# A change to a kernel

A Trainium2 kernel in Tile. Each change is traced through the code before it is run; then its result is given, and at the end why.

## The inputs

From the reference program:

~~~python
kernel_name = 'mk_gnn_resnorm_d1_gnn_r8_608c05'
~~~

The reference program's inputs, by name, type and shape:

~~~text
x: float32 [6250, 256]
src: int32 [200000]
dst: int32 [200000]
L0_gnn_W_gc: float32 [256, 256]
L0_gnn_b_gc: float32 [256]
L0_gnn_W_res: float32 [256, 256]
L0_gnn_b_res: float32 [256]
L0_gnn_Wg: float32 [256, 64]
L0_gnn_bg: float32 [64]
L0_gnn_w1: float32 [64, 256, 512]
L0_gnn_b1: float32 [64, 512]
L0_gnn_w2: float32 [64, 512, 256]
L0_gnn_b2: float32 [64, 256]
L0_gnn_gamma: float32 [256]
L0_gnn_beta: float32 [256]
~~~

## The kernel

This version passes the check below. Parts that the changes do not touch are left out, as marked.

~~~python
from contextlib import ExitStack
import concourse.bass as bass
import concourse.tile as tile
from concourse import mybir
from concourse.bass import ds
from concourse.masks import make_identity
from concourse._compat import with_exitstack
F32 = mybir.dt.float32
F32R = mybir.dt.float32r
BF16 = mybir.dt.bfloat16
FP16 = mybir.dt.float16
I32 = mybir.dt.int32
# ... lines 13 to 20 left out
PSUM = bass.MemoryType.PSUM
# ... lines 22 to 26 left out
N = 6250
# ... lines 28 to 36 left out
NGR = 1568
NGU = -(-NE // 128)
WIN = 128
# ... lines 40 to 44 left out
UNIT = 0.25
UNIT_CODE, CLASS_CODE = 13 << 2, 8 << 2
NU = -(-NT // 3)
# ... lines 48 to 61 left out
LEVELS = 64
def _place(r):
    return r + sum(min(r, h) for h in HAVE), 1 + sum(r < h for h in HAVE), next(s for a, s in SIZES if r < a)
SYNCED = mybir.DependencyInfo(mybir.DependencyClass.Sync, mybir.DependencyReason.DATA)
def _node(g):
    return N * min(1.0, g * 128 / NE) ** 2
def _plan():
    def density(g):
        return NE / (2.0 * (N * max(_node(g), 0.5)) ** 0.5)
    def spread(g, k):
        return _node(g + k) - _node(g) + (4.2 * (128.0 * k) ** 0.5 / density(g + k) if k else 0.0)
    def span(g, k):
        return 1.0 + spread(g, k)
# ... lines 75 to 87 stand in the diff
                    n += 1
                if not fits(g, k, w, n):
                    continue
                n = min(n, (OPENING if g == 0 else SECOND if g < 2 * SECOND else NGU) // k)
# ... lines 92 to 97 left out
        dense.append((g, k, w, n))
# ... lines 99 to 101 left out
    while g < NGU:
        k = 1
        while g + k < NGU and span(g, k + 1) <= WIN:
            k += 1
        gather.append((g, k))
        g += k
    return dense, gather
DENSE, GATHER = _plan()
GD = GATHER[0][0]
ND = len(DENSE)
WMAX = max(c[2] for c in DENSE)
NPM = -(-max(c[3] for c in DENSE) // 8) * 8
# ... lines 114 to 120 stand in the diff
BELOW = [max(0, int(_node(c[0]) - MARGIN) // TP) for c in DENSE]
ABOVE = [NT] + [-(-int(_node(c[0]) + WIN + MARGIN) // TP) for c in GATHER[:-1]]
LOW = [b * TP for b in BELOW] + [0] * len(GATHER)
HIGH = [N] * ND + [a * TP - WIN for a in ABOVE[1:]] + [N]
@with_exitstack
def gnn_moe_kernel(ctx, tc, x_in, x_turned, src, dst, bases, nexts, firsts, parts, lasts, runs, W_gc, b_gc, W_res, b_res, Wg, bg, w1, b1, w2, b2,
                   gamma, beta, out):
    nc = tc.nc
    V, S, G, T = nc.vector, nc.scalar, nc.gpsimd, nc.tensor
    def floor_div(o, v, by):
        V.tensor_scalar(o, v, 1.0 / by, 0.5 / by - 0.5, op0=ALU.mult, op1=ALU.add)
        V.tensor_scalar(o, o, MAGIC, MAGIC, op0=ALU.add, op1=ALU.subtract)
    def node_rows(ap, t0, n):
        return ap[t0 * TP:(t0 + n) * TP, :].rearrange("(t p) d -> p t d", p=TP)
# ... lines 135 to 144 left out
    dram = ctx.enter_context(tc.tile_pool(name="dram", bufs=1, space=DRAM))
# ... lines 146 to 148 left out
    x_dram = dram.tile([N, D], F32, name="x_dram")
    mis_dram = dram.tile([128, NGR], F32, name="mis_dram")
    y_dram = dram.tile([2 * N + 128 * COLS, D], F32, name="y_dram")
    const = ctx.enter_context(tc.tile_pool(name="const", bufs=1))
# ... lines 153 to 155 left out
    G.iota(iota_f, pattern=[[1, 128]], base=0, channel_multiplier=0,
           allow_small_or_imprecise_dtypes=True)
    iota_2 = const.tile([128, max(128, NU * WMAX), 2], BF16, name="iota_2")
    V.tensor_copy(iota_2[:, :128, :], iota_f[:, :, None].to_broadcast([128, 128, 2]))
    for a in range(128, NU * WMAX, 128):
        m = min(128, NU * WMAX - a)
        V.tensor_scalar(iota_2[:, a:a + m, :], iota_f[:, :m, None].to_broadcast([128, m, 2]), float(a), None, op0=ALU.add)
    pidx = const.tile([128, 1], F32, name="pidx")
    G.iota(pidx, pattern=[[0, 1]], base=0, channel_multiplier=1,
           allow_small_or_imprecise_dtypes=True)
# ... lines 166 to 170 left out
    with tc.using_default_side("right"):
        keeping = tc.tile_pool(name="keep", bufs=1)
# ... lines 173 to 180 left out
    with tc.tile_pool(name="edges", bufs=1) as ep, \
            tc.tile_pool(name="ps_s", bufs=1, space=PSUM) as ps_s, \
            tc.tile_pool(name="ps_g", bufs=1, space=PSUM) as ps_g, ExitStack() as later:
        srcg = ep.tile([128, NGR - GD], I32, name="srcg")
        nc.scalar.dma_start(out=srcg, in_=src[:, GD:])
        key = ep.tile([128, NQ * PAIRS], BF16, name="key")
        place_in = ep.tile([128, NQ * PAIRS], U16, name="place_in")
        floor_in = ep.tile([128, TP, 2], U16, name="floor_in")
        keyg = ep.tile([128, NGR - GD], FP16, name="keyg")
# ... lines 190 to 195 left out
        s_out = ep.tile([TP, NT], F32, name="s_out")
        some = ep.tile([1, 1], I32, name="some")
# ... lines 198 to 203 left out
                .to_broadcast([128, n // 2, m, 2])
        def hot_pairs(o, t, c0, n, m):
            V.tensor_tensor(o, pairs(t, c0, n, m),
# ... lines 207 to 213 stand in the diff
            to = p + EARLY_P // 2 if p < KEPT - EARLY_P // 2 else p - KEPT + EARLY_P // 2 if p < KEPT else p
            pair_of[p] = ep.tile([TP, 2, 2 * D], F32R, name=f"h{p}", tag=f"h{to}")
        for p in range(KEPT - EARLY_P // 2):
            new_pair(p)
        quad_of = [ep.tile([128, 4, 2, TP], F32, name=f"x{q}", tag=f"h{KEPT + q}", padded_shape=[128, 4, 2, 128])
# ... lines 219 to 223 left out
        def projected(t0, bank, w):
            to = bank[:TP, :].rearrange("p (u d) -> p u d", u=2)
            for u in range(2):
                for k in range(2):
                    T.matmul(to[:, u, :], quad_of[(t0 + u) // 4][:, (t0 + u) % 4, k, :], w[:, k, :], start=(k == 0), stop=(k == 1))
            return to
# ... lines 230 to 234 left out
        with tc.tile_pool(name="late", bufs=1) as lp, tc.tile_pool(name="both", bufs=2) as bp, \
                tc.tile_pool(name="deg", bufs=1) as dp, tc.tile_pool(name="hot", bufs=2) as hp, \
                tc.tile_pool(name="ps_deg", bufs=1, space=PSUM) as ps_deg, \
                tc.tile_pool(name="ps_a", bufs=2, space=PSUM) as ps_a:
            ones = dp.tile([128, NC], F32, name="ones")
            V.memset(ones, 1.0)
            following = lp.tile([128, NGR], F32, name="following", tag="dst")
            hi = lp.tile([128, NGR], F32, name="hi", tag="b")
            zeros = lp.tile([128, D + 2], F32, name="zeros")
            unfit = lp.tile([128, GD], FP16, name="unfit")
            fit = lp.tile([128, NGR - GD], FP16, name="fit")
            kd_all = dp.tile([128, NQ * PAIRS], FP16, name="kd")
            kd, kc = kd_all[:, :GD], key[:, :GD]
            srcf = dp.tile([128, NGR], F32, name="srcf")
            CG, NOW = 56, 64
            HEAD = 3 * CG
# ... lines 251 to 257 left out
            part = dp.tile([128, 2, ND], F32, name="part")
            G.dma_start(out=part, in_=parts.rearrange("p (k c) -> p k c", k=2))
# ... lines 260 to 276 left out
            past = upmost[:, :NGR - GD]
            rows_w = dp.tile([128, 2, ND], F32, name="rows_w")
            a, wides = 0, []
            for c, (g0, k, w, n) in enumerate(DENSE):
                if c == ND - 1 or DENSE[c + 1][2] != w:
                    G.memset(wide[:, DENSE[a][0]:g0 + k * n], float(w - 1))
                    wides.append((DENSE[a][0], g0 + k * n, w))
                    S.activation(rows_w[:, 0, a:c + 1], ones[:, a:c + 1], AF.Copy, scale=float(w - 1))
                    a = c + 1
            S.activation(rows_w[:, 1, :], rows_w[:, 0, :], AF.Copy, scale=-1.0, bias=float(WIDE - 1))
# ... lines 287 to 292 left out
            if GD % PAIRS:
# ... lines 294 to 308 left out
            code = dp.tile([128, NGR], U16, name="code")
            upper = dp.tile([128, NGR], U16, name="upper")
# ... lines 311 to 332 left out
            steps = dp.tile([128, LEVELS, 2], F32, name="steps")
            G.memset(steps[:, :, 0:1], -32.0)
            for a in range(0, LEVELS, 8):
                G.memset(steps[:, a:a + 8, 1:2], (256.0 if a < LEVELS // 2 else -256.0) / (1 << a // 8 % 4))
            G.memset(steps[:, LEVELS // 2 - 1, 1:2], -2.0)
# ... lines 338 to 345 left out
            def windows():
# ... lines 347 to 356 left out
                V.tensor_tensor(pos, part[:, 0, :], first[:, :ND], ALU.subtract)
                G.tensor_tensor(okc, okc, first[:, :ND], ALU.subtract)
                G.tensor_tensor(okc, okc, rows_w[:, 0, :], ALU.add)
                G.tensor_tensor(part[:, 1, :], part[:, 1, :], part[:, 0, :], ALU.subtract)
            def off_parts():
                V.tensor_tensor(away[:, 0, :], part[:, 1, :], rows_w[:, 0, :], ALU.is_gt)
                V.tensor_scalar(away[:, 1, :], part[:, 1, :], 0.0, None, op0=ALU.is_lt)
# ... lines 364 to 384 left out
            def residual(t0):
                pr = projected(t0, ps_a.tile([128, 512], F32, name="pr"), w_res)
                rx = bp.tile([TP, 2, D], F32, name="rx")
                S.copy(rx, pr)
                node_dma(nc.sync, False, rx, node_rows(r_dram, t0, 2))
# ... lines 390 to 396 stand in the diff
                8: lambda: V.tensor_tensor(kd, dstf[:, :GD], base, ALU.subtract),
                10: lambda: V.scalar_tensor_tensor(kc, kd, 0.0, upmost, op0=ALU.max, op1=ALU.min),
                12: lambda: V.tensor_tensor(unfit, kc, kd, ALU.not_equal),
                16: lambda: S.activation(kd, unfit, AF.Copy, accum_out=nmis[:, 0:1]),
                17: lambda: S.activation(mf[:, :GD], unfit, AF.Copy, scale=-4.0 * FAR, bias=4.0 * FAR),
                18: lambda: V.tensor_scalar(past, keyg, 0.0, None, op0=ALU.is_ge),
                20: lambda: V.scalar_tensor_tensor(fit, keyg, float(WIN), past, op0=ALU.is_lt, op1=ALU.mult),
                21: lambda: S.activation(past, fit, AF.Copy, accum_out=nmis[:, 1:2]),
                22: lambda: S.activation(mf[:, GD:], fit, AF.Copy, scale=FAR),
                24: lambda: G.dma_start(out=mis_dram, in_=mf),
# ... lines 407 to 414 stand in the diff
                V.tensor_tensor(hot_row, pairs(code, c0, CG, LEVELS),
                                floors[:, None, :, :].to_broadcast([128, CG // 2, LEVELS, 2]), ALU.max)
                hot_col = hp.tile([128, CG // 2, NT, 2], BF16, name="hot_col")
                V.tensor_tensor(hot_col, pairs(hi_b, c0, CG, NT),
                                tiles_2[:, None, :, :].to_broadcast([128, CG // 2, NT, 2]), ALU.is_equal)
                bytes_of = hot_row.bitcast(FP8).rearrange("p c m (r b) -> p c m r b", r=2)
                if i == 2:
                    split(HEAD, NGR)
# ... lines 423 to 425 left out
                    V.tensor_scalar(past_1, hi_b[:, :NQ * PAIRS], 2.0 * NU, None, op0=ALU.is_ge)
                    V.scalar_tensor_tensor(third, hi_b[:, :NQ * PAIRS], 4.0 * NU, past_1, op0=ALU.is_ge, op1=ALU.add, saturate=False)
                    class_in = upper.bitcast(BF16)[:, :NQ * PAIRS]
                    V.tensor_scalar(class_in, third, float(CLASS_CODE), float((1 << 8) + UNIT_CODE), op0=ALU.mult, op1=ALU.add)
                    V.scalar_tensor_tensor(place_in, lo_t[:, :NQ * PAIRS], 256.0, class_in, op0=ALU.mult, op1=ALU.add)
                    V.scalar_tensor_tensor(past_1, third, -2.0 * NU, hi_b[:, :NQ * PAIRS], op0=ALU.mult, op1=ALU.add)
                    for g, h, w in wides:
                        S.activation(wide[:, g:h], past_1[:, g:h], AF.Copy, scale=0.5 * w)
# ... lines 434 to 440 left out
                if i == 8:
                    G.tensor_tensor(bsum, bsum, bres, ALU.add)
                if i in masks:
# ... lines 444 to 461 stand in the diff
                    nc.scalar.dma_start(out=z_dram[6272:ACW, :], in_=zeros[:ACW - 6272, :])
                if i % 3 == 2 and 5 <= i <= 23:
                    r = (i - 2) // 3 * 7
# ... lines 465 to 469 left out
                if i == 7:
                    S.activation(keyg[:, NGU - GD:], dstf[:, NGU:], AF.Copy)
                if i == NGR // CG - 1:
# ... lines 473 to 478 left out
            V.tensor_mul(rise[:, 1:, :], rise[:, 1:, :], steps[:, :LEVELS - 1, :])
# ... lines 480 to 487 left out
            V.tensor_scalar_max(s_out, pd, 1.0)
            S.activation(s_out, s_out, AF.Sqrt)
            off_windows()
            V.reciprocal(s_out, s_out)
# ... lines 492 to 508 left out
        def ranked(o, tmp, pick, rk, n):
            first = V.tensor_tensor(tmp, pick, rk[:, :, None, :].to_broadcast([TP, n, 2, E]), ALU.mult).ins
            with nc.allow_low_precision(reason="whole numbers up to 124"):
                V.tensor_reduce(o.rearrange("p j t -> p t j"), tmp, AX.X, ALU.add)
            return first
        def add_to_nodes(res, idx):
            G.indirect_dma_start(out=z_dram[:, :], out_offset=bass.IndirectOffsetOnAxis(ap=idx, axis=0),
# ... lines 516 to 522 stand in the diff
            lo_bufs = [hc.tile([128, PAIRS // 2, 128, 2], U16, name=f"lo{i}", bufs=1) for i in range(3)]
            for lo in lo_bufs:
                G.memset(lo[:, :, TP:, :], 0)
                G.memset(lo[:, :, TP:TP + 1, :], UNIT_CODE)
            after = xs.tile([TP, 2, D + 2], F32, name="z")[:, 0, :TP]
            G.tensor_scalar(after, iota_f[:TP, :TP], -1.0, pidx[:TP], op0=ALU.add, op1=ALU.is_equal)
# ... lines 529 to 541 stand in the diff
            NR = 8
            ring = []
            for i in range(NR):
                r = rp.tile([128, 2 * D + 2], F32R, name=f"r{i}")
                G.memset(f32(r[:, 2 * D:2 * D + 1]), 1.0)
                G.memset(f32(r[:, 2 * D + 1:]), 0.0)
                ring.append(r)
            G.memset(words[1], 0)
# ... lines 550 to 552 left out
            def add_rows(pg, r, hot, first, last):
                T.matmul(pg, hot, r[:, D:], start=first, stop=False)
                T.matmul(pg[:, :D], hot, r[:, :D], start=False, stop=last)
            def rows_of(col, name):
                to = rsp.tile([WIN, WIN], F32, name=name)
                V.tensor_scalar(to, iota_f, shift[:, col:col + 1], None, op0=ALU.is_equal)
                return to
            def sums_done(res, c):
                row = nc.values_load(base_i[0:1, c:c + 1], engines=(SP_E,), min_val=0, max_val=N,
# ... lines 562 to 568 stand in the diff
            def halves(t):
                p = t // 2
                ps = early_p[p // 2][:, p % 2] if p < EARLY_P else projected(t - 1, (banks[1], spare_bank)[p % 2], w_gc)
                scaled = p < EARLY_P and p % 2
# ... lines 573 to 578 stand in the diff
                for u in range(2):
                    if scaled:
                        G.tensor_tensor(rows[u][:, D:], ps[:, u, :], f32(rows[u][:, :D]), ALU.subtract)
                    else:
                        V.scalar_tensor_tensor(rows[u][:, D:], ps[:, u, :], s_out[:, t - 1 + u:t + u],
# ... lines 584 to 586 left out
            def steps_of(p):
                if p not in held_rows:
                    return
                rows = held_rows.pop(p)
                bank = ps_c.tile([128, 512], F32, name="pc")[:TP].rearrange("p (u d) -> p u d", u=2)
                for u in range(2):
                    for k in range(2):
                        T.matmul(bank[:, u, :], back, rows[u][:, k * D:(k + 1) * D], start=(k == 0), stop=(k == 1))
                if p not in pair_of:
                    new_pair(p)
                S.copy(pair_of[p][:, :, :D], bank)
                V.tensor_tensor(pair_of[p][:, :, D:], bank, f32(pair_of[p][:, :, :D]), ALU.subtract)
# ... lines 599 to 617 left out
            groups = [(c, j, i) for c, (g0, k, w, n) in enumerate(DENSE) for j in range(n) for i in range(k)]
            hots, los = {}, {}
            row_sums = cp.tile([NU, WIN], F32R, name="row_sums")
            two = cp.tile([NU, 2], F32R, name="two")
            G.memset(f32(two), 1.0)
            def lo_of(q):
                if q < NQ:
                    lo = lo_bufs[q % 3]
                    V.tensor_tensor(lo[:, :, :TP, :], pairs(place_in, q * PAIRS, PAIRS, TP),
                                    floor_in[:, None, :, :].to_broadcast([128, PAIRS // 2, TP, 2]), ALU.max)
                    los[q] = lo.bitcast(WIDE8).rearrange("p c m (r b) -> p c m r b", r=2)
            def hot_of(q):
                if q < NQ:
                    m = NU * max(DENSE[groups[g][0]][2] for g in range(q * PAIRS, min(q * PAIRS + PAIRS, GD)))
                    hots[q] = hc.tile([128, PAIRS // 2, m, 2], BF16, name="hotk", padded_shape=[128, PAIRS // 2, NU * WMAX, 2])
                    hot_pairs(hots[q], key, q * PAIRS, PAIRS, m)
            making = {1: lo_of, 5: hot_of}
            def put_in(to, pc):
                return S.activation(to, pc, AF.Copy, scale=1.0 / UNIT)
            def apart(c, i, t0, t1):
                b, u = t0 // NU, t0 % NU
# ... lines 639 to 677 stand in the diff
                                              skip_runtime_bounds_check_because="clipped to the window")
                        put = put_in(words[c % 2][:, :, 1:w], pc[:, :, 1:])
                        to, had = words[c % 2][:, :, 0:1], words[(c - 1) % 2][:, :, ds(step, 1)]
# ... lines 681 to 702 stand in the diff
                if t % 12 == 7 and 0 <= 4 * (c - 1) + t // 12 <= YR:
                    zero_rows(4 * (c - 1) + t // 12)
                if t == 1:
                    nc.sync.dma_start(out=row_sums.bitcast(I32), in_=words[c % 2][TP:TP + 1, :, :WIN])
                if t == 24:
                    V.tensor_copy(row_sums, row_sums.bitcast(I32))
                if t == 30:
# ... lines 710 to 712 left out
                    S.activation(live["resd"][:, D:], by, AF.Copy, scale=ok)
# ... lines 714 to 720 left out
            def read_right():
# ... lines 722 to 724 left out
                bank = banks[ND % 2]
                T.transpose(bank[:, :128], whole.to_broadcast([128, 128]), ident)
                T.transpose(bank[:, 128:128 + TP], each.to_broadcast([TP, 128]), ident[:TP, :TP])
                V.tensor_reduce(unread, bank[:, :128], AX.X, ALU.add)
                V.tensor_tensor(unread, bank[:, 128:129], unread, ALU.is_equal)
# ... lines 730 to 748 left out
            def x_load(rows_z, rows_r, n):
                z = xs.tile([TP, 2, D + 2], F32, name="z")
                xr = xs.tile([TP, 2, D], F32, name="xr2")
                node_dma(nc.sync, True, z[:, :n, :], rows_z)
                node_dma(nc.sync, True, xr[:, :n, :], rows_r)
                return z, xr
            def x_make(z, xr, n, rows_x):
                s_in = xs.tile([TP, 2], F32, name="s_in")
                def roots():
                    V.tensor_scalar_max(s_in[:, :n], z[:, :n, D], 1.0)
                    S.activation(s_in[:, :n], s_in[:, :n], AF.Sqrt)
                def biased():
                    V.tensor_tensor(xr[:, :n, :], xr[:, :n, :], bsum[:, None, :].to_broadcast([TP, n, D]), ALU.add)
                    V.reciprocal(s_in[:, :n], s_in[:, :n])
                def scaled(u):
                    V.scalar_tensor_tensor(xr[:, u, :], z[:, u, :D], s_in[:, u:u + 1], xr[:, u, :],
                                           op0=ALU.mult, op1=ALU.add)
                    if u == n - 1:
                        node_dma(nc.sync, False, xr[:, :n, :], rows_x)
                return [roots, biased] + [lambda u=u: scaled(u) for u in range(n)]
            def x_turn(bank, xr, n):
                for u in range(n):
                    for k in range(2):
                        T.transpose(bank[:, (2 * u + k) * TP:(2 * u + k + 1) * TP], xr[:, u, k * 128:(k + 1) * 128],
                                    ident[:TP, :TP])
                xT = xs.tile([128, 4 * TP], F32, name="xT", bufs=1)
                S.copy(xT[:, :2 * n * TP], bank[:, :2 * n * TP])
                return xT
            def x_logits(bank, xT, n):
                for u in range(n):
                    for k in range(2):
                        T.matmul(bank[:TP, u * E:(u + 1) * E], xT[:, (2 * u + k) * TP:(2 * u + k + 1) * TP],
                                 wgate[:, k, :], start=(k == 0), stop=(k == 1))
            def x_top(bank, n, to, toi):
# ... lines 783 to 785 left out
                def biased():
                    V.tensor_tensor(logit[:, :n, :], bank[:TP, :n * E].rearrange("p (t e) -> p t e", t=n),
# ... lines 788 to 794 left out
                def copied():
                    V.tensor_copy(to, best[:, :n, :2])
                    V.tensor_copy(toi, besti[:, :n, :2])
                return [biased, largest, places, copied]
            def x_rank(bank, n, toi, ranks, counted, picks):
# ... lines 800 to 803 left out
                turned = bank[:, 128:128 + n * (TP + 1)].rearrange("p (t c) -> p t c", t=n)
                def cast():
                    V.tensor_copy(eb, toi)
                def multiplied():
                    for j in range(2):
                        T.matmul(bank[:TP, :n * E], below_b, pick[:, :, j, :], start=(j == 0), stop=(j == 1))
                    for u in range(n):
                        T.matmul(turned[:, u, :], pick[:, u].rearrange("p j e -> p (j e)"), ident_1, start=True, stop=True)
                def summed():
                    live["ranked"] = ranked(ranks, tmp, pick, bank[:TP, :n * E].rearrange("p (t e) -> p t e", t=n), n)
                def copied():
                    c = S.copy(counted, turned[:, :, TP]).ins
                    tc.add_manual_dep(c, live["ranked"].name, SYNCED, reason="one bank, one engine at a time")
# ... lines 817 to 819 left out
            def x_next(c):
# ... lines 821 to 828 left out
                    return
                live["x"] = (t0, *x_load(node_rows(z_dram, t0, 2), node_rows(r_dram, t0, 2), 2))
            def x_step(c, t):
# ... lines 832 to 844 stand in the diff
                        live["xT"] = (now[0], x_turn(bank, now[2], 2))
                    if c and (c, t) != (ND - 1, 30):
                        x_next(c)
                if u == logits and "xT" in live:
                    x_logits(bank, live["xT"][1], 2)
                if u == tops[0] and "xT" in live:
                    t0 = live.pop("xT")[0]
                    live["steps"] = x_top(bank, 2, top[:, t0:t0 + 2, :], topi[:, t0:t0 + 2, :])
                    live["at_x"] = t0
                if u in tops and live.get("steps"):
                    live["steps"].pop(0)()
                if u == ranks[0] and "at_x" in live:
                    t0 = live.pop("at_x")
                    live["steps"] = x_rank(bank, 2, topi[:, t0:t0 + 2, :], rank_in[:, :, t0:t0 + 2],
                                           count_in[:, t0:t0 + 2], pick_t[:, t0:t0 + 2, :])
# ... lines 860 to 865 stand in the diff
                made_of = 1
                cuts = [0, 9, NU, NU + 9, 2 * NU, 2 * NU + 8, NT]
                def both(t):
# ... lines 869 to 886 stand in the diff
                for c in range(1, ND):
                    g0, k, w, n = DENSE[c]
                    for j in range(n):
                        at = 1 + j * 34 // n if c == 1 else NT * (c - 2) + 35 + j * NT // n
                        for g in range(g0 + j * k, g0 + j * k + k):
                            if g % PAIRS == 0 or g == g0:
                                run = todo.setdefault(at, [])
                            run.append(g)
                def spent(c):
                    if c >= ND:
                        return 13.0, 5.0
                    g0, k, w, n = DENSE[c]
                    return 13.9 + n * k * (0.02 + 0.0071 * w), 5.0 + n * (0.19 + k * (0.105 + 0.0089 * w))
                def step_us(c):
                    te, ve = (0.7 * a + 0.3 * b for a, b in zip(spent(c + 1), spent(c + 2)))
                    return max(te / 0.83, ve / 0.78) / NT
                for c in range(ND):
                    for t in range(NT):
                        for g in todo.get(NT * c + t, []):
                            yield 0.0, lambda g=g: count(g)
                        for at, p in ((41, 0), (43, 1), (46, 2), (48, 3), (51, 4), (54, 5)):
                            d = c + 1 if at < NT else c
                            if t == at % NT and 0 < d < ND:
                                yield 0.0, lambda d=d, p=p: apart(d, p, cuts[p], cuts[p + 1])
                        if c == 0 and made_of <= NT + 1:
                            yield 1.4, lambda t=made_of: both(t)
                            made_of += 2
                            if made_of > NT + 1:
                                yield 0.0, begin_rows
# ... lines 916 to 921 stand in the diff
            rows = [(i, g) for i, (g0, k) in reversed(list(enumerate(GATHER))) for g in range(g0, g0 + k)]
            before_rows = next(i for i, (_, run) in enumerate(work) if run is begin_rows)
            lead = sum(us for us, _ in work[:before_rows]) + LEAD
            every = (sum(us for us, _ in work) - lead - 5.0) / len(rows)
            batch = {}
            def hot_rows(n):
                if n >= len(rows):
                    return
                i, g = rows[n]
                m = min(HB, GATHER[i][0] + GATHER[i][1] - g)
                hot = hg.tile([128, HB, WIN], F32R, name="hot")
# ... lines 933 to 939 stand in the diff
                if g == g0:
                    live["pg"] = ps_g.tile([WIN, D + 2], F32, name="pg", padded_shape=[WIN, 512])
                hot, further = batch.pop(n)
                if further is not None:
                    hot_rows(further)
                top = i == len(GATHER) - 1
                add_rows(live["pg"], ring[n % NR], hot, g == g0, top and g == g0 + k - 1)
# ... lines 947 to 963 left out
            for us, run in work:
                run()
                now += us
                while n < len(rows) and now > max(lead + n * every, held):
                    gather(n)
                    n += 1
                    if n < len(rows) and rows[n][0] != rows[n - 1][0]:
                        held = now + HOLD
# ... lines 972 to 977 left out
            ge = later.enter_context(tc.tile_pool(name="gen", bufs=1))
# ... lines 979 to 988 left out
            with tc.For_i(0, n_groups, 1) as gi:
# ... lines 990 to 1004 left out
                pe = ps_c.tile([128, 2, 128], F32, name="pe", tag="pc", padded_shape=[128, 2, 256])
# ... lines 1006 to 1020 left out
                with tc.For_i(0, n_win, 1):
                    at = ge.tile([128, 1], F32, name="at")
# ... lines 1023 to 1027 left out
                    hot = hg.tile([128, WIN], F32R, name="hot_e", tag="hot", padded_shape=[128, HB * WIN])
# ... lines 1029 to 1034 left out
            with tc.For_i(0, NT, 1) as ti:
                def rows_at(ap):
                    return ap[0:N, :].rearrange("(t p) d -> t p d", p=TP)[ds(ti, 1)].rearrange("t p d -> p t d")
                z, xr = x_load(rows_at(z_dram), rows_at(r_dram), 1)
# ... lines 1039 to 1041 left out
                most = ge.tile([TP, 1, 2], F32, name="most")
# ... lines 1043 to 1087 left out
    before = rt.tile([128, NT + 1], F32, name="before")
# ... lines 1089 to 1094 left out
    G.iota(dump, pattern=[[128, COLS]], base=2 * N + 1, channel_multiplier=1,
           allow_small_or_imprecise_dtypes=True)
# ... lines 1097 to 1126 left out
        S.activation(q_p, q, AF.Copy, scale=digit[:, j:j + 1])
# ... lines 1128 to 1140 left out
        for t0, j in UNITS:
# ... lines 1142 to 1156 left out
        V.scalar_tensor_tensor(idp, idf, 0.0, dump, op0=ALU.is_equal, op1=ALU.mult)
# ... lines 1158 to 1172 left out
    def turn(t):
# ... lines 1174 to 1192 left out
    def slots(o, n, ranks):
# ... lines 1194 to 1198 left out
        carry = past[:, :, o:o + n]
        V.tensor_scalar(carry, s, 128.0, None, op0=ALU.is_ge)
# ... lines 1201 to 1215 left out
        t0, j = u
# ... lines 1217 to 1228 left out
    for t0 in range(ta, tb, 2):
# ... lines 1230 to 1244 left out
    for k, (t0, z) in enumerate(zs.items()):
# ... lines 1246 to 1264 left out
        for t0 in range(a, b, 10):
# ... lines 1266 to 1274 left out
        V.max(out=best[:, t, :], in_=logit[:, t, :])
        V.max_index(out=besti[:, t, :], in_max=best[:, t, :], in_values=logit[:, t, :])
# ... lines 1277 to 1309 left out
    V.scalar_tensor_tensor(scr, own_p, own, lower, op0=ALU.is_equal, op1=ALU.mult, accum_out=place)
# ... lines 1311 to 1313 left out
        V.scalar_tensor_tensor(first_b, place, float(h), first_b if k else place, op0=ALU.min, op1=ALU.add)
    first_m = rt.tile([128, 2], BF16, name="first_m")
    V.tensor_scalar(first_m, part_of, first_b, None, op0=ALU.mult)
# ... lines 1317 to 1330 left out
        V.scalar_tensor_tensor(lack, past, float(c), lack if k else blk, op0=ALU.is_ge, op1=ALU.add)
    col = rt.tile([TP, 2, NT], F32, name="col")
    V.scalar_tensor_tensor(col, past, 1.0, blk, op0=ALU.add, op1=ALU.add)
    V.scalar_tensor_tensor(col, lack, float(MOST), col, op0=ALU.is_lt, op1=ALU.mult)
# ... lines 1335 to 1346 left out
    def layer_weights(at, engines=(SP_E,)):
# ... lines 1348 to 1352 left out
    def layer_bias(at, er=None):
# ... lines 1354 to 1399 left out
    V.tensor_scalar(g1, g2, 1.0, None, op0=ALU.add)
# ... lines 1401 to 1426 left out
    with tc.tile_pool(name="ex", bufs=2) as xp, \
            tc.tile_pool(name="ps_t", bufs=1, space=PSUM) as ps_t, \
            tc.tile_pool(name="ps_h", bufs=4, space=PSUM) as ps_h, \
            tc.tile_pool(name="ps_y", bufs=2, space=PSUM) as ps_y:
        written = []
        def free_of_last(w):
            written.append(w)
            if len(written) > AHEAD:
                for u in written[-AHEAD:-1]:
                    tc.declare_no_dep(w, u, reason="different rows of y_dram")
                tc.add_manual_dep(w, written[-AHEAD - 1].name, SYNCED, reason="the fourth write before")
# ... lines 1438 to 1488 left out
            py = ps_y.tile([128, D], F32, name="py")
# ... lines 1490 to 1498 left out
                py = ps_y.tile([128, D], F32, name="py")
# ... lines 1500 to 1510 left out
        def columns(tab, e):
# ... lines 1512 to 1515 left out
        def slotted():
            rows = [rows_in(columns(ids, e), slots_of_turn[e]) for e in range(EARLY)]
            xgTs = [turned_in(rows[0], slots_of_turn[0])]
            for e in range(-1, E):
# ... lines 1520 to 1528 left out
                if e >= 0:
                    alone = turns[e] not in beside and turns[e] not in beside.values()
                    to = columns(dest, e)
# ... lines 1532 to 1566 left out
        with tc.For_i(0, n_left, 1), tc.tile_pool(name="all", bufs=1) as ap:
            with tc.For_i(0, E, 1) as r:
# ... lines 1569 to 1580 left out
                with tc.For_i(0, FULL, 1) as i:
                    idc = xp.tile([128, 1], I32, name="idc")
                    V.tensor_copy(idc, ids8[:, ds(i, 1)])
                    to = xp.tile([128, 1], I32, name="toc")
# ... lines 1585 to 1587 left out
    with tc.tile_pool(name="fin", bufs=1) as fp, tc.tile_pool(name="gat", bufs=7) as gp, \
            tc.tile_pool(name="fl", bufs=2) as fl, \
            tc.tile_pool(name="ps_m", bufs=1, space=PSUM) as ps_m, \
            tc.tile_pool(name="ps_f", bufs=6, space=PSUM) as ps_f, tc.manual_schedule():
# ... lines 1592 to 1597 left out
        for t0 in range(0, NT, 2):
# ... lines 1599 to 1613 left out
                offsets[p] = ps_f.tile([TP, 2, D], F32, name="offset")
# ... lines 1615 to 1624 left out
        scale = fp.tile([TP, D], F32, name="scale")
        V.scalar_tensor_tensor(scale, pv, 1.0 / N, msq, op0=ALU.mult, op1=ALU.subtract)
        V.tensor_scalar(scale, scale, 0.0, BN_EPS, op0=ALU.max, op1=ALU.add)
# ... lines 1628 to 1634 left out
        part = {}
        groups, t0 = [], 0
# ... lines 1637 to 1684 left out
def kernel(**inputs):
# ... lines 1686 to 1692 left out
    def put(name, a):
        arrays[f"in_{name}_dram"] = a
        args.append(nc.dram_tensor(f"in_{name}_dram", a.shape, _mybir.dt.from_np(a.dtype), kind="ExternalInput").ap())
# ... lines 1696 to 1732 left out
~~~

## The check

Each version is built for the chip and then run in the instruction-level simulator with its race detector on. The run must end, and the outputs must be finite and agree with the reference within bounds. A version can fail by a data race, a semaphore race, a deadlock, NaN or inf, wrong values, a read of memory that it has not written, or a refusal by the build. The simulator fills memory that was never written with NaN and refuses most reads of bytes that still belong to an earlier tile. Tile gives a tile its slot at its first write; tiles of one tag take their slots in the order in which the code first writes them, while other ready work may be reordered; a deadlock over slots is found when the kernel is built.

## Change 1, to the kernel above

~~~diff
--- before.py
+++ after.py
@@ -75,13 +75,13 @@
     def fits(g, k, w, n):
         return span(g + (n - 1) * k, k) <= w and spread(g, (n - 1) * k) + 1.0 + w <= WIDE and span(g, n * k) <= WIN
     def cost(k, w, n):
-        te = (13.8 + n * k * (0.027 + 0.0071 * w)) / 0.83
-        ve = (4.0 + n * (0.19 + k * (0.105 + 0.0089 * w))) / 0.8
-        return max(te, ve, (8.5 + n * 0.35) / 0.83)
+        te = (14.2 + n * k * (0.02 + 0.0071 * w)) / 0.83
+        ve = (5.0 + n * (0.19 + k * (0.105 + 0.0089 * w))) / 0.78
+        return max(te, ve, (10.5 + n * (0.15 + w * 0.013)) / 0.75)
     dense, g, us = [], 0, 10.0
     while us < (NGU - g) * 1.45:
         best = None
-        for w in range(2, 11):
+        for w in range(2, 13):
             for k in range(1, 12):
                 n = 1
                 while fits(g, k, w, n + 1):
@@ -114,7 +114,7 @@
 NC = ND + len(GATHER)
 PAIRS = 8
 NQ = -(-GD // PAIRS)
-HOLD = 1.5
+HOLD = 2.5
 LONG = 31
 RUNS = 112
 RUN_COLS = -(-GD // RUNS)
@@ -207,7 +207,7 @@
                             iota_2[:, None, :m, :].to_broadcast([128, n // 2, m, 2]), ALU.is_equal)
         QUADS = -(-NT // 4)
         KEPT = NT // 2 - QUADS
-        EARLY_P = KEPT
+        EARLY_P = KEPT - 2
         early_p = [ep.tile([TP, 2, 2, D], F32, name=f"p{j}", tag=f"h{j}") for j in range(EARLY_P // 2)]
         pair_of = {}
         def new_pair(p):
@@ -390,7 +390,7 @@
             def ahead_of_degrees(p):
                 pr = projected(2 * p, ps_a.tile([128, 512], F32, name="pr"), w_gc)
                 S.copy(early_p[p // 2][:, p % 2], pr)
-            jobs = {-1: range(0, 1), 0: range(1, 4), 2: range(4, EARLY_P - 1), NGR // CG - 2: range(EARLY_P - 1, EARLY_P)}
+            jobs = {0: range(0, 1), 1: range(1, EARLY_P - 2), NGR // CG - 2: range(EARLY_P - 2, EARLY_P)}
             dstf = lp.tile([128, NGR], F32, name="dstf", tag="dst")
             mf = lp.tile([128, NGR], F32, name="mf", tag="b")
             masks = {
@@ -407,8 +407,6 @@
             }
             off = [(S.activation, (keyg[:, g0 - GD:g0 - GD + k], dstf[:, g0:g0 + k], AF.Identity),
                     neg[:, ND + c:ND + c + 1]) for c, (g0, k) in enumerate(GATHER)]
-            for p in jobs[-1]:
-                ahead_of_degrees(p)
             for i in range(NGR // CG):
                 c0 = i * CG
                 hot_row = hp.tile([128, CG // 2, LEVELS, 2], U16, name="hot_row")
@@ -444,18 +442,14 @@
                     masks[i]()
                 if i == 10:
                     placed()
-                if i == 2:
-                    for p in jobs[2]:
-                        ahead_of_degrees(p)
                 for c in range(CG):
                     r = c % 2
                     T.matmul(degp[64 * r:64 * r + NT], hot_col[:, c // 2, :, r],
                              bytes_of[:, c // 2, :, r, :], start=(c0 + c < 2), stop=(c0 + c >= NGR - 2))
                 if 0 < i <= NT // 2:
                     residual(2 * i - 2)
-                if i != 2:
-                    for p in jobs.get(i, ()):
-                        ahead_of_degrees(p)
+                for p in jobs.get(i, ()):
+                    ahead_of_degrees(p)
                 if i == 5:
                     for k in range(2):
                         nc.scalar.dma_start(out=h_dram[N:N + 1, k * D:(k + 1) * D], in_=zeros[0:1, :D])
@@ -516,7 +510,7 @@
                                  in_=res, in_offset=None, compute_op=ALU.add)
         with tc.tile_pool(name="xs", bufs=1) as xs, tc.tile_pool(name="hotg", bufs=2) as hg, \
                 tc.tile_pool(name="res", bufs=1) as rsp, tc.tile_pool(name="rows", bufs=1) as rp, \
-                tc.tile_pool(name="hotc", bufs=3) as hc, tc.tile_pool(name="cnt", bufs=1) as cp, \
+                tc.tile_pool(name="hotc", bufs=2) as hc, tc.tile_pool(name="cnt", bufs=1) as cp, \
                 tc.tile_pool(name="ps_c", bufs=5, space=PSUM) as ps_c:
             words = [cp.tile([128, NU, WIDE], I32, name=f"words{i}") for i in range(2)]
             counts = cp.tile([TP, NT, WIN], F32R, name="counts")
@@ -529,13 +523,8 @@
             HB = 4
             back = hg.tile([128, HB, WIN], F32R, name="hot")[:TP, 0, :TP]
             G.tensor_tensor(back, ident[:TP, :TP], after, ALU.subtract)
-            for p in range(1, EARLY_P, 2):
-                for u in range(2):
-                    one = early_p[p // 2][:, 1, u, :]
-                    G.tensor_scalar(one, one, s_out[:, 2 * p + u:2 * p + u + 1], None, op0=ALU.mult)
-                if p == 1:
-                    for clear, a, b in ((V, 0, 9), (G, 9, NU)):
-                        clear.memset(words[0][:, a:b, :], 0)
+            for clear, a, b in ((V, 0, 9), (G, 9, NU)):
+                clear.memset(words[0][:, a:b, :], 0)
             read_sums = cp.tile([TP, 6 * ND], F32, name="read_sums")
             all_sums = cp.tile([WIN, ND], F32, name="all_sums")
             unread = ep.tile([128, 1], F32, name="unread")
@@ -562,7 +551,7 @@
                                      skip_runtime_bounds_check_because="at most N")
                 nc.sync.dma_start(out=z_dram[ds(row, WIN), :], in_=res)
             ends_met = {}
-            live = {"carry": []}
+            live = {}
             stages = [counts.rearrange("p t w -> p (t w)")[:, i * 2 * D:(i + 1) * 2 * D] for i in range(NT * WIN // (2 * D))]
             stages += [r[:TP, :2 * D] for r in ring]
             held_rows = {}
@@ -573,6 +562,7 @@
                 rows = held_rows[t // 2] = [stages[(u - NT) % len(stages)] for u in (t - 1, t)]
                 for u in range(2):
                     if scaled:
+                        S.activation(ps[:, u, :], ps[:, u, :], AF.Copy, scale=s_out[:, t - 1 + u:t + u])
                         S.copy(rows[u][:, :D], ps[:, u, :])
                     else:
                         S.activation(rows[u][:, :D], ps[:, u, :], AF.Copy, scale=s_out[:, t - 1 + u:t + u])
@@ -639,39 +629,45 @@
                 each = words[c % 2].bitcast(U8).rearrange("p u (w f) -> p u w f", f=4)
                 S.activation(counts[:, t0:t1, :], each[:TP, u:u + t1 - t0, :WIN, b], AF.Copy,
                              accum_out=read_sums[:, 6 * c + i:6 * c + i + 1])
+            def most_of(c):
+                return min(3, 512 // (NU * DENSE[c][2]))
+            ended, to_copy, to_add = [], [], []
+            adds_of, puts_of = [[] for _ in DENSE], [[] for _ in DENSE]
             def count(g):
                 c, j, i = groups[g]
                 g0, k, w, n = DENSE[c]
                 r = g % PAIRS
                 if i == 0:
-                    if j == 0:
-                        live["adds"], live["carry"], live["puts"], live["ended"] = [], [], [], []
-                    most = most_of(c)
-                    if j % most == 0:
+                    if j % most_of(c) == 0:
                         live["bank"] = ps_c.tile([128, 512], F32, name="pc")
-                    live["pc"] = live["bank"][:, j % most * NU * w:(j % most + 1) * NU * w]
+                    live["pc"] = live["bank"][:, j % most_of(c) * NU * w:(j % most_of(c) + 1) * NU * w]
                 T.matmul(live["pc"], los[g // PAIRS][:, r // 2, :, r % 2, 0], hots[g // PAIRS][:, r // 2, :NU * w, r % 2],
                          start=(i == 0), stop=(i == k - 1))
                 if i == k - 1:
+                    ended.append((j, live["pc"].rearrange("p (u w) -> p u w", w=w)))
+                    if j % most_of(c) == most_of(c) - 1 or j == n - 1:
+                        to_copy.append((c, ended[:]))
+                        ended.clear()
+                if r in making:
+                    making[r](g // PAIRS + (2 if r == 1 else 1))
+            def further():
+                if to_add:
+                    added(*to_add.pop(0))
+                if to_copy:
+                    copied_in(*to_copy.pop(0))
+            def finished():
+                while to_add or to_copy:
+                    further()
+            def copied_in(c, parts):
+                w, bank = DENSE[c][2], []
+                for j, pc in parts:
                     if j % 8 == 0:
                         _, live["at"] = nc.values_load_multi_w_load_instructions(
                             places[c:c + 1, j:j + 8], engines=(ACT_E, DVE_E), min_val=0, max_val=WIDE - w,
                             skip_runtime_bounds_check_because="clipped to what the window leaves")
-                    live["ended"].append((j, live["at"][j % 8], live["pc"].rearrange("p (u w) -> p u w", w=w)))
-                    if j % most_of(c) == most_of(c) - 1 or j == n - 1:
-                        copied_in(c)
-                if r in making:
-                    making[r](g // PAIRS + 2)
-                if i == k - 1 and j == n - 1:
-                    carried(0)
-            def most_of(c):
-                return min(3, 512 // (NU * DENSE[c][2]))
-            def copied_in(c):
-                w, bank = DENSE[c][2], []
-                carried(1)
-                for j, at, pc in live["ended"]:
+                    at = live["at"][j % 8]
                     if c == 0 and j == 0:
-                        live["puts"].append(put_in(words[0][:, :, :w], pc).ins)
+                        puts_of[c].append(put_in(words[0][:, :, :w], pc).ins)
                         continue
                     if j == 0:
                         step = nc.values_load(step_i[0:1, c:c + 1], engines=(DVE_E,), min_val=0, max_val=WIN - 1,
@@ -681,22 +677,19 @@
                     else:
                         put = put_in(words[c % 2][:, :, 1:][:, :, ds(at, w - 1)], pc[:, :, 1:])
                         to = had = words[c % 2][:, :, ds(at, 1)]
-                    for a in live["adds"]:
+                    for a in adds_of[c]:
                         tc.declare_no_dep(put.ins, a, reason="other columns of the window, another bank")
                     bank.append((to, pc[:, :, 0:1], had))
-                    live["puts"].append(put.ins)
-                live["carry"].append((bank, len(live["puts"])))
-                live["ended"] = []
-            def carried(but):
-                while len(live["carry"]) > but:
-                    bank, upto = live["carry"].pop(0)
-                    for to, more, had in bank:
-                        add = V.scalar_tensor_tensor(to, more, 1.0 / UNIT, had, op0=ALU.mult, op1=ALU.add).ins
-                        tc.add_manual_dep(add, live["puts"][upto - 1].name, SYNCED,
-                                          reason="its bank, and the column of the part in front")
-                        for a in live["puts"][upto:]:
-                            tc.declare_no_dep(add, a, reason="columns behind it, another bank")
-                        live["adds"].append(add)
+                    puts_of[c].append(put.ins)
+                to_add.append((c, bank, len(puts_of[c])))
+            def added(c, bank, upto):
+                for to, more, had in bank:
+                    add = V.scalar_tensor_tensor(to, more, 1.0 / UNIT, had, op0=ALU.mult, op1=ALU.add).ins
+                    tc.add_manual_dep(add, puts_of[c][upto - 1].name, SYNCED,
+                                      reason="its bank, and the column of the part in front")
+                    for a in puts_of[c][upto:]:
+                        tc.declare_no_dep(add, a, reason="columns behind it, another bank")
+                    adds_of[c].append(add)
             def multiply(c, t):
                 sm, ok = banks[c % 2], okc[:, c:c + 1]
                 T.matmul(sm, counts[:, t, :], hrow(t), start=(t == 0), stop=(t == NT - 1))
@@ -832,13 +825,10 @@
                 bank = banks[(c + 1) % 2]
                 twice = c >= ND - 2
                 u = (t - 4) % 20 if twice else t - 4
-                makes, turn, logits, tops, ranks = ((0, 2, 4, 5), 6, 9, (10, 11, 12, 13), (14, 14, 15, 17, 19)) if twice else \
-                    ((0, 2, 4, 6), 11, 20, (23, 25, 26, 27), (28, 29, 32, 36, 39))
-                if u == 0 and "x" in live:
-                    t0, z, xr = live["x"]
-                    live["steps"] = x_make(z, xr, 2, node_rows(x_dram, t0, 2))
-                if u in makes and live.get("steps"):
-                    live["steps"].pop(0)()
+                root, makes, turn, logits, tops, ranks = (18, (0, 2, 3), 6, 9, (10, 11, 12, 13), (14, 14, 15, 17, 19)) \
+                    if twice else (39, (0, 2, 4), 10, 19, (22, 24, 25, 26), (27, 28, 30, 33, 36))
+                if u in makes and live.get("makes"):
+                    live["makes"].pop(0)()
                 if u == turn:
                     now = live.pop("x", None)
                     if now:
@@ -860,6 +850,10 @@
                 for _ in range(ranks.count(u)):
                     if live.get("steps"):
                         live["steps"].pop(0)()
+                if u == root and "x" in live:
+                    t0, z, xr = live["x"]
+                    live["makes"] = x_make(z, xr, 2, node_rows(x_dram, t0, 2))
+                    live["makes"].pop(0)()
             def begin_rows():
                 first_rows()
             def dense():
@@ -869,18 +863,20 @@
                     if t < NT:
                         halves(t)
                     steps_of(t // 2 - 1)
-                for q in range(2):
-                    lo_of(q)
-                    hot_of(q)
+                lo_of(0)
+                hot_of(0)
+                lo_of(1)
                 for _ in range(2):
                     both(made_of)
                     made_of += 2
                 g, n = 0, DENSE[0][1] * DENSE[0][3]
                 for g in range(n):
                     yield 0.3, lambda g=g: count(g)
+                    yield 0.0, further
                     if g % 2 and made_of < NT:
                         yield 1.4, lambda t=made_of: both(t)
                         made_of += 2
+                yield 0.0, finished
                 for p in range(6):
                     yield 0.0, lambda p=p: apart(0, p, cuts[p], cuts[p + 1])
                 todo = {}
@@ -916,6 +912,9 @@
                         if c == 0 and t == 45:
                             yield 0.0, lambda: left_edges()
                         yield step_us(c), lambda c=c, t=t: multiply(c, t)
+                        if t == 40:
+                            yield 0.0, finished
+                        yield 0.0, further
                         if 4 <= t < 44:
                             yield 0.0, lambda c=c, t=t: x_step(c, t)
             work = list(dense())
@@ -933,7 +932,7 @@
                 V.tensor_tensor(hot[:, :m, :], keyg[:, g - GD:g - GD + m, None].to_broadcast([128, m, WIN]),
                                 iota_f[:, None, :].to_broadcast([128, m, WIN]), ALU.is_equal)
                 for u in range(m):
-                    batch[n + u] = (hot[:, u, :], n + m if u == 0 else None)
+                    batch[n + u] = (hot[:, u, :], n + m if u == min(2, m - 1) else None)
             def gather(n):
                 i, g = rows[n]
                 g0, k = GATHER[i]
~~~

### Trace

1. The hunks, in order.
- `cost`: new constants and `w` up to 12. This changes `DENSE`, `GATHER`, `GD`, `ND`, `WMAX`.
- `HOLD` 2.5: pacing only.
- `EARLY_P = KEPT - 2`: tags `h0..h24`, `early_p`, `pair_of`.
- `jobs`: when `ahead_of_degrees` runs; `jobs[-1]` and the `i == 2` block go.
- `hotc` bufs 3 to 2: slots of `hotk`.
- The `G.tensor_scalar` scaling of odd early pairs goes; `halves` gains an in-place `S.activation`.
- `live = {}`; `count`, `copied_in`, `added`, `further`, `finished` replace `carried`: `pc` banks, `words`, registers.
- `x_step`: `makes` split from `steps`, a `root` step, new times.
- `dense`: opening order, `further` and `finished` yields.
- `batch`: the next one-hot batch is made at `u == min(2, m - 1)`.

2. Tags. With N = 6250 and NT = 50 (TP = 125), QUADS = 13, KEPT = 12, EARLY_P = 10. `early_p` has 5 tiles, `h0..h4`. `new_pair(p)` gives p + 5 for p < 7 (`h5..h11`), p - 7 for 7..11 (`h0..h4`), and p above. `range(KEPT - EARLY_P // 2)` is 0..6, so no pair tile of `h0..h4` is requested early. All three kinds take 4096 bytes: 2·2·256·4, 2·512·4, and 4·2·128·4 padded.

3. Can a pair overwrite an early product still wanted? Pair 7 takes `h0`, holding pairs 0 and 1; `steps_of(7)` follows `halves` of pair 8. Pair 11 takes `h4`, holding pairs 8 and 9, after `halves` of pair 12. Pairs 10 and 11 now come from `projected`, which reads `quad_of[5]`, tag `h17`. Pair 17 takes that much later. Pair 24 takes `h24`, quad 12, and `steps_of(24)` comes after `halves(49)`. Closed.

4. `jobs`: i = 0 does pair 0, i = 1 does 1..7, i = 26 does 8 and 9. NGR // CG is 28, so 26 is reached. All ten are written before `halves`. The printed readers of `jobs[-1]` and `jobs[2]` are gone with their keys.

5. Is scaling still applied once? For odd p < 10, `S.activation(ps[:, u, :], ps[:, u, :], AF.Copy, scale=s_out[...])` scales in place, then `S.copy` rounds it into `rows` and `G.tensor_tensor` subtracts. The column t - 1 + u equals 2p + u. `ps` is `early_p`, in SBUF, so GpSimd may read it. Pair 11 is not `scaled`, so GpSimd does not meet `spare_bank`; it takes the VectorE branch. The words[0] memset is kept, in 0..9 and 9..NU. One concern: ScalarE read-after-write on the same engine needs a semaphore by the Trainium skill's VectorE page; the framework tracks these tile accesses and supplies it.

6. `w` to 12. NU = 17, so NU·w = 204 columns and `most_of` = min(3, 512 // 204) = 2; two parts take 408 of 512 fp32, within the single bank that the Trainium skill's PSUM page allows a matmul output. `iota_2` is sized `max(128, NU * WMAX)`; its loop fills 128..203. Key values reach 203, exact in BF16 below 256. `hotk` takes 4·204·2·2 = 3264 bytes, two slots 6528, against 8160 for three at w = 10. No growth.

7. Lookahead. Opening: lo 0, hot 0, lo 1. At q = 0, r = 1 `lo_of(2)`; r = 5 `hot_of(1)`. Group 8 needs lo 1 and hot 1: both present. In general `lo_of(q + 2)` writes the buffer of q - 1, whose matmuls are traced; `hot_of(q + 1)` takes the slot of q - 1. The last q is stopped by `q < NQ`. Two slots suffice.

8. Deferred copies. `count` appends (j, pc) to `ended` and moves them at bank end to `to_copy`. `further` first does `added`, then `copied_in`, so `to_add` never exceeds one entry. Could register values go wrong? `copied_in` loads eight at j % 8 == 0 and takes `live["at"][j % 8]` per part, in FIFO order; parts 6, 7, 8 load afresh at 8. APs kept in `bank` hold the earlier values across a load, and each load makes new values. Window c's entries all precede c + 1's, so `live["at"]` does not mix windows.

9. Declared non-dependencies. A put of part j writes columns from at_j + 1 on; earlier adds write at_i ≤ at_j. Disjoint, and the banks differ because a batch's adds are issued after that batch's puts. An add has a Sync edge to `puts_of[c][upto - 1]`, its bank's last put, so ScalarE and VectorE do not meet in that bank. `puts_of[c][upto:]` is empty when `added` runs, since `further` adds first. Lists are per window, so a put of c + 1 keeps its dependence on the j = 0 add of c that reads `words[(c - 1) % 2]`.

10. Is a window complete before `apart`? Window 0: `finished` comes before `apart(0, ...)`. Window 1: positions 1..34 of c = 0. Window c > 1: from 35 of c - 2 to 34 of c - 1. `finished` at t = 40 precedes `apart` at 41. It also flushes early banks of the next window, into the other `words`, whose last `apart` was at t = 4. At c = ND - 1 nothing is counted, so nothing is left over.

11. Slots of `pc`: five. Held are one being filled, those awaiting copy and one awaiting add, plus one from `steps_of`. At most one part per position `at` for n ≤ 34, with the groups counted in blocks of up to eight in one slot, and at least two parts a bank mean that `further` once per t keeps up on average. The exact n rests on left-out constants; `further` runs each slot regardless. No slot cycle appears.

12. `x_step`. `x_make` on two tiles gives roots, biased, scaled 0, scaled 1. The first is popped at root, the other three by `makes`, (0, 2, 4) or (0, 2, 3), before `turn`. Ordinary: root 39 is t = 43, inside `4 <= t < 44`. Twice: root 18 is t = 22 and 42. Crossing from ND - 3 to ND - 2 works, as u = 0 follows. At (ND - 1, 30) no `x_next` runs, so t = 42 finds no "x". Rank steps at 19 use `live["steps"]`, now separate. `s_in` has one slot; its next write at root follows the previous `scaled`. The load moves from t = 15 to t = 14; the dependence rule inside `node_dma` and `x_next` is left out.

13. Stages. `stages` has 12 pieces of `counts` and 8 of `ring`; u = 30..41 use `counts`. Would `halves` of these run after `apart(0)`? Running before it needs the opening to count at least about 38 groups. The cap OPENING is unchanged but not printed, and n·k stays near it for small w at g = 0, where `_node` is tiny. Not closed by a printed line, though nothing points to a failure.

14. `batch`: `u == min(2, m - 1)` always occurs before group n + m is popped, m = 1 included. `hot, further = batch.pop(n)` is local to `gather`, so it does not hide the new function. The two `hot` slots are enough; `back` is last read before `begin_rows`.

15. Weighing. No certain fault was found. Residual risks are the changed plan against unseen constants (step 13) and the earlier row load (step 12). The riskiest new access is the delayed VectorE add on a `pc` bank and `words`, closed by `tc.add_manual_dep(add, puts_of[c][upto - 1].name, SYNCED, ...)` and by `finished` at t = 40. The forecast is that it passes.

Verdict before the run: it passes the check (chance of passing: 77 in 100).

### Result

The version passed the check. It also gave the right result on a Trainium2 chip.

## Why change 1 passed

A near version deadlocked:

~~~text
DeadlockException: Deadlock detected!
Tile hotk_6010 (needed by I-6011, InstTensorTensor from kernel.py::206) is waiting for a slot of tag 'hotk' (without tag= or offset=, a tile's tag is its name) of pool 'hotc' (bufs=2); all of that tag's slots are held by hotk_5875, hotk_5935.
If the tiles on a line above must be live at the same time, raise bufs= for their tag or give some of them another tag.
  line 1728, in kernel: with _tile.TileContext(nc) as tc:
~~~

From that version to this one:

~~~diff
--- before.py
+++ after.py
@@ -650,5 +650,5 @@
                         ended.clear()
                 if r in making:
-                    making[r](g // PAIRS + 2)
+                    making[r](g // PAIRS + (2 if r == 1 else 1))
             def further():
                 if to_add:
@@ -864,7 +864,7 @@
                         halves(t)
                     steps_of(t // 2 - 1)
-                for q in range(2):
-                    lo_of(q)
-                    hot_of(q)
+                lo_of(0)
+                hot_of(0)
+                lo_of(1)
                 for _ in range(2):
                     both(made_of)
~~~

The easiest place to break was `hotc` going from `bufs=3` to `bufs=2`. `count(g)` issues its matmul and then runs `making`, so at r = 5 groups 6 and 7 of the same q have not yet read `hots[q]`.

The near version opened with `hot_of(0)` and `hot_of(1)`, and at r = 5 called `hot_of(q + 2)`. At q = 0 that asks for a third `hotk` while both slots are held. Its message shows such a wait: `hotk_6010` waits, `hotk_5875` and `hotk_5935` hold. The message gives no q. The release of `hots[0]` needs matmuls written after the new tile's first write. Which further edge closes the cycle is not printed.

Here `(2 if r == 1 else 1)` makes r = 5 write q + 1, into the slot of q - 1, whose last matmul is already written; at q = 0 the second slot is free. The opening leaves out `hot_of(1)`, and group 5 makes it before group 8 reads it. `lo_of` keeps distance 2 because `lo_bufs` has three tiles.

In the kernel before the change, `bufs=3` covered q, q + 1 and q + 2. The rule, that tiles live together need as many slots, comes from the message.

The trace in hindsight. The deciding step is 7: it runs the opening and r = 1, r = 5, and finds `hot_of(q + 1)` in the slot of q - 1, so two slots suffice. It does not say that distance 2 would fail. Step 11 assumes n ≤ 34, a value that rests on left-out constants; step 12 leaves the rule inside `node_dma` and `x_next` open; step 13 leaves open whether the opening counts 38 groups. Its 38 recounts: `halves(41)` is the nineteenth call after the first two, at g = 37. The simulator pass settles these three for the simulator, and the right result on the chip covers the run made there. Neither shows which unseen line protects them.

To carry over. When a rotating pool loses a buffer, count the tiles still to be read at the point in the code where the next one is first written, with the opening's tiles included, and check that the lookahead distance shrank with it.
